# Swin block kernel: reworked PE waits for the q/k and value projections that share the two pst PSUM banks

A Trainium2 kernel in raw Bass, reviewed for correctness before it was run.

## The reference

~~~python
import numpy as np
import jax
import jax.numpy as jnp
def _softmax(x, axis=-1):
    return jax.nn.softmax(x, axis=axis)
def _gelu(x):
    return jax.nn.gelu(x, approximate=True)
def _silu(x):
    return jax.nn.silu(x)
def _sigmoid(x):
    return jax.nn.sigmoid(x)
def _layernorm(x, axis=-1, eps=1e-05):
    m = jnp.mean(x, axis=axis, keepdims=True)
    v = jnp.var(x, axis=axis, keepdims=True)
    return (x - m) / jnp.sqrt(v + eps)
def _scatter_add(tgt, idx, src, axis=0):
    return tgt.at[idx].add(src)
def _segment_sum(src, seg, n):
    return jax.ops.segment_sum(src, seg, n)
kernel_name = 'mk_conv_seq_d1_conv_nhwc128_r4_9134ee'
def setup_inputs(seed: int=0):
    np.random.seed(seed)
    _w = jnp.asarray
    def _rec_inputs():
        import jax
        import jax.numpy as jnp
        _gk = jax.random.key(seed)
        x = -0.000125 + 0.9999 * jax.random.normal(jax.random.fold_in(_gk, 1), (8, 16, 128, 32), jnp.float32)
        return x
    x = _rec_inputs()
    def _L0_conv_setup():
        import jax, jax.numpy as jnp
        import numpy as np
        DIM, HEADS = (32, 4)
        WH, WW = (4, 32)
        SH, SW = (2, 2)
        H, W, B = (16, 128, 8)
        N = WH * WW
        HD = DIM // HEADS
        SCALE = HD ** (-0.5)
        NHW, NWW = (H // WH, W // WW)
        NWIN = NHW * NWW
        def _rel_pos_index():
            coords = np.stack(np.meshgrid(np.arange(WH), np.arange(WW), indexing='ij'))
            flat = coords.reshape(2, -1)
            rel = (flat[:, :, None] - flat[:, None, :]).transpose(1, 2, 0)
            rel[:, :, 0] += WH - 1
            rel[:, :, 1] += WW - 1
            rel[:, :, 0] *= 2 * WW - 1
            return rel.sum(-1)
        def _attn_mask():
            img = np.zeros((H, W))
            cnt = 0
            for h in (slice(0, -WH), slice(-WH, -SH), slice(-SH, None)):
                for w in (slice(0, -WW), slice(-WW, -SW), slice(-SW, None)):
                    img[h, w] = cnt
                    cnt += 1
            mw = img.reshape(NHW, WH, NWW, WW).transpose(0, 2, 1, 3).reshape(-1, N)
            diff = mw[:, None, :] - mw[:, :, None]
            return np.where(diff != 0, -100.0, 0.0).astype(np.float32)
        _RPI = _rel_pos_index()
        _MASK = _attn_mask()
        def _layernorm(x, g, b):
            m = jnp.mean(x, axis=-1, keepdims=True)
            v = jnp.mean(jnp.square(x - m), axis=-1, keepdims=True)
            return (x - m) * jax.lax.rsqrt(v + 1e-05) * g + b
        key = jax.random.key(seed)
        ks = jax.random.split(key, 6)
        s = 0.02
        return {'x': jax.random.normal(ks[0], (B, H, W, DIM), jnp.float32), 'g1': jnp.ones((DIM,), jnp.float32), 'b1': jnp.zeros((DIM,), jnp.float32), 'qkv_w': jax.random.normal(ks[1], (DIM, 3 * DIM), jnp.float32) * s, 'qkv_b': jnp.zeros((3 * DIM,), jnp.float32), 'rpb': jax.random.normal(ks[2], ((2 * WH - 1) * (2 * WW - 1), HEADS), jnp.float32) * s, 'proj_w': jax.random.normal(ks[3], (DIM, DIM), jnp.float32) * s, 'proj_b': jnp.zeros((DIM,), jnp.float32), 'g2': jnp.ones((DIM,), jnp.float32), 'b2': jnp.zeros((DIM,), jnp.float32), 'fc1_w': jax.random.normal(ks[4], (DIM, 4 * DIM), jnp.float32) * s, 'fc1_b': jnp.zeros((4 * DIM,), jnp.float32), 'fc2_w': jax.random.normal(ks[5], (4 * DIM, DIM), jnp.float32) * s, 'fc2_b': jnp.zeros((DIM,), jnp.float32)}
    _L0_conv_all = _L0_conv_setup()
    _L0_conv_in = {k: v for k, v in _L0_conv_all.items() if k in ('g1', 'b1', 'qkv_w', 'qkv_b', 'rpb', 'proj_w', 'proj_b', 'g2', 'b2', 'fc1_w', 'fc1_b', 'fc2_w', 'fc2_b')}
    del _L0_conv_all
    return {'x': x, 'L0_conv_g1': _L0_conv_in['g1'], 'L0_conv_b1': _L0_conv_in['b1'], 'L0_conv_qkv_w': _L0_conv_in['qkv_w'], 'L0_conv_qkv_b': _L0_conv_in['qkv_b'], 'L0_conv_rpb': _L0_conv_in['rpb'], 'L0_conv_proj_w': _L0_conv_in['proj_w'], 'L0_conv_proj_b': _L0_conv_in['proj_b'], 'L0_conv_g2': _L0_conv_in['g2'], 'L0_conv_b2': _L0_conv_in['b2'], 'L0_conv_fc1_w': _L0_conv_in['fc1_w'], 'L0_conv_fc1_b': _L0_conv_in['fc1_b'], 'L0_conv_fc2_w': _L0_conv_in['fc2_w'], 'L0_conv_fc2_b': _L0_conv_in['fc2_b']}
def reference(x, L0_conv_g1, L0_conv_b1, L0_conv_qkv_w, L0_conv_qkv_b, L0_conv_rpb, L0_conv_proj_w, L0_conv_proj_b, L0_conv_g2, L0_conv_b2, L0_conv_fc1_w, L0_conv_fc1_b, L0_conv_fc2_w, L0_conv_fc2_b):
    import jax
    import jax.numpy as jnp
    def _L0_conv_ref(x, g1, b1, qkv_w, qkv_b, rpb, proj_w, proj_b, g2, b2, fc1_w, fc1_b, fc2_w, fc2_b):
        import jax, jax.numpy as jnp
        import numpy as np
        DIM, HEADS = (32, 4)
        WH, WW = (4, 32)
        SH, SW = (2, 2)
        H, W, B = (16, 128, 8)
        N = WH * WW
        HD = DIM // HEADS
        SCALE = HD ** (-0.5)
        NHW, NWW = (H // WH, W // WW)
        NWIN = NHW * NWW
        def _rel_pos_index():
            coords = np.stack(np.meshgrid(np.arange(WH), np.arange(WW), indexing='ij'))
            flat = coords.reshape(2, -1)
            rel = (flat[:, :, None] - flat[:, None, :]).transpose(1, 2, 0)
            rel[:, :, 0] += WH - 1
            rel[:, :, 1] += WW - 1
            rel[:, :, 0] *= 2 * WW - 1
            return rel.sum(-1)
        def _attn_mask():
            img = np.zeros((H, W))
            cnt = 0
            for h in (slice(0, -WH), slice(-WH, -SH), slice(-SH, None)):
                for w in (slice(0, -WW), slice(-WW, -SW), slice(-SW, None)):
                    img[h, w] = cnt
                    cnt += 1
            mw = img.reshape(NHW, WH, NWW, WW).transpose(0, 2, 1, 3).reshape(-1, N)
            diff = mw[:, None, :] - mw[:, :, None]
            return np.where(diff != 0, -100.0, 0.0).astype(np.float32)
        _RPI = _rel_pos_index()
        _MASK = _attn_mask()
        def _layernorm(x, g, b):
            m = jnp.mean(x, axis=-1, keepdims=True)
            v = jnp.mean(jnp.square(x - m), axis=-1, keepdims=True)
            return (x - m) * jax.lax.rsqrt(v + 1e-05) * g + b
        mask = jnp.asarray(_MASK)
        y = _layernorm(x, g1, b1)
        y = jnp.roll(y, (-SH, -SW), axis=(1, 2))
        xw = y.reshape(B, NHW, WH, NWW, WW, DIM).transpose(0, 1, 3, 2, 4, 5)
        xw = xw.reshape(B * NWIN, N, DIM)
        qkv = (xw @ qkv_w + qkv_b).reshape(B * NWIN, N, 3, HEADS, HD)
        qkv = qkv.transpose(2, 0, 3, 1, 4)
        q, k, v = (qkv[0] * SCALE, qkv[1], qkv[2])
        attn = jnp.einsum('bhid,bhjd->bhij', q, k)
        bias = rpb[_RPI.reshape(-1)].reshape(N, N, HEADS).transpose(2, 0, 1)
        attn = attn + bias[None]
        attn = attn.reshape(B, NWIN, HEADS, N, N) + mask[None, :, None]
        attn = jax.nn.softmax(attn.reshape(B * NWIN, HEADS, N, N), axis=-1)
        o = jnp.einsum('bhij,bhjd->bhid', attn, v)
        o = o.transpose(0, 2, 1, 3).reshape(B * NWIN, N, DIM)
        o = o @ proj_w + proj_b
        o = o.reshape(B, NHW, NWW, WH, WW, DIM).transpose(0, 1, 3, 2, 4, 5)
        o = o.reshape(B, H, W, DIM)
        o = jnp.roll(o, (SH, SW), axis=(1, 2))
        x = x + o
        z = _layernorm(x, g2, b2)
        z = jax.nn.gelu(z @ fc1_w + fc1_b, approximate=False) @ fc2_w + fc2_b
        return x + z
    def _gn(v, G=32, eps=1e-05):
        B_, H_, W_, C_ = v.shape
        g = v.reshape(B_, H_, W_, G, C_ // G)
        m = jnp.mean(g, axis=(1, 2, 4), keepdims=True)
        s = jnp.var(g, axis=(1, 2, 4), keepdims=True)
        return ((g - m) / jnp.sqrt(s + eps)).reshape(v.shape)
    def _ln_c(v, eps=1e-06):
        m = jnp.mean(v, axis=-1, keepdims=True)
        s = jnp.var(v, axis=-1, keepdims=True)
        return (v - m) / jnp.sqrt(s + eps)
    def _ln_t(v, eps=1e-05):
        m = jnp.mean(v, axis=-1, keepdims=True)
        s = jnp.var(v, axis=-1, keepdims=True)
        return (v - m) / jnp.sqrt(s + eps)
    def _to_tokens(v):
        B_, H_, W_, C_ = v.shape
        return v.reshape(B_, H_ * W_, C_)
    def _from_tokens(t, like):
        return t.reshape(like.shape)
    x = _L0_conv_ref(x, L0_conv_g1, L0_conv_b1, L0_conv_qkv_w, L0_conv_qkv_b, L0_conv_rpb, L0_conv_proj_w, L0_conv_proj_b, L0_conv_g2, L0_conv_b2, L0_conv_fc1_w, L0_conv_fc1_b, L0_conv_fc2_w, L0_conv_fc2_b)
    return x
_drawn_inputs = setup_inputs
def setup_inputs(seed=0):
    import zlib
    import numpy as np
    out = dict(_drawn_inputs(seed))
    spreads = {'L0_conv_g1': (1.0, 0.6),
     'L0_conv_b1': (0.0, 0.8),
     'L0_conv_qkv_b': (0.0, 0.738),
     'L0_conv_proj_b': (0.0, 0.1),
     'L0_conv_g2': (1.0, 0.6),
     'L0_conv_b2': (0.0, 0.8),
     'L0_conv_fc1_b': (0.0, 0.592),
     'L0_conv_fc2_b': (0.0, 0.1)}
    factors = {'L0_conv_qkv_w': 8.0,
     'L0_conv_rpb': 8.0,
     'L0_conv_proj_w': 6.383,
     'L0_conv_fc1_w': 4.332,
     'L0_conv_fc2_w': 3.306}
    for name, (base, spread) in spreads.items():
        noise = np.random.default_rng([zlib.crc32(name.encode()), seed]).standard_normal(out[name].shape)
        drawn = base * np.exp(spread * noise) if base else spread * noise
        out[name] = jnp.asarray(drawn.astype(out[name].dtype))
    for name, factor in factors.items():
        out[name] = (out[name] * factor).astype(out[name].dtype)
    return out
~~~

## The kernel before

This version failed with a data race:

~~~text
PsumBankConflict: PSUM bank conflict (core 0): Activation READ(pst1) and the earlier PE WRITE(pst1) both use PSUM bank 7, partitions 0-31, and nothing orders them: the earlier instruction is PE instruction #21 and engine Activation is only synchronized with PE instructions through #16. Two engines may not access one 2048-byte PSUM bank within the same 32-partition quadrant at the same time, reads included and whether or not their bytes overlap (here partitions 0-127 on PE and 0-127 on Activation): the bank is one single-ported RAM per partition and the hardware does not arbitrate. On trn2 the NEFF runs to completion and NRT reports TRAINIUM_NC_ERROR_TYPE_PSUM_COLLISION (NRT_EXEC_COMPLETED_WITH_ERR, code 1004), a colliding read can return corrupted data and a colliding Activation or DVE write is mostly dropped; measured for every pairing of a PE write, an Activation read or write and a DVE read or write in one block, clean across quadrants and across banks. Order the two with a semaphore wait, or put them on different banks. (neuron-cc's scheduler fences such pairs, in a pass concourse does not run; Tile serializes the accesses to each PSUM bank.)
Prior Instruction I-2335 :  PE Matmult out=[dt.float32@pst1_set+384:[[512, 128], [1, 128]]] in=[dt.float32@wv_s_set:[[128, 128], [1, 128]], dt.float32@yT_set+384:[[1024, 128], [1, 128]]] start_tensor_calc=True stop_tensor_calc=True tile_size=(128, 128) tile_position=(0, 0)  update:S[vp_done]++1
[cut]
~~~

~~~python
from contextlib import ExitStack
import concourse.bass as bass
from concourse import mybir
B, H, W, C = 8, 16, 128, 32
HEADS, HD = 4, 8
WH, WW, SHIFT = 4, 32, 2
TOK = WH * WW
GW = W // WW
NG = H // WH
WPI = GW * NG
NWIN = B * WPI
NGRP = B * NG
F = 4 * C
HTOK = HEADS * TOK
IMG = WPI * C
SCALE = HD ** -0.5
EPS = 1e-5
NPART = 3
SLOT_PARTS = ((0, 0, 0, 1, 1, 2), (0, 1, 2, 0, 1, 0))
NSLOT = len(SLOT_PARTS[0])
KROWS = HD * NSLOT
MROWS = 2
HALF = WPI // 2 * TOK
_WIDTHS = dict(g1=1, b1=1, g2=1, b2=1, qkb=1, qks=1, fc1b=1, fc2b=1, colscale=128, wqk=256, wv=128,
               ident=128, flip=128, vb=128, wp=128, sel=HEADS * HD + HEADS, pb=C, mask=3 * 128, w1=GW * F, w2=C)
PCOL, _at = {}, 0
for _n, _w in _WIDTHS.items():
    PCOL[_n] = (_at, _at + _w)
    _at += _w
NPCOL = _at
LEAD = 8
HEAD_STEPS = 5
LOOPS = 3
BODY = 2 * WPI
TAIL_STEPS = 5
def swin_kernel(nc, x, params, rel1, rel2, scratch, out):
    fp32, bf16 = mybir.dt.float32, mybir.dt.bfloat16
    ALU, ACT, AX = mybir.AluOpType, mybir.ActivationFunctionType, mybir.AxisListType
    with ExitStack() as ctx:
        def sb(name, shape, dt=fp32):
            return ctx.enter_context(nc.sbuf_tensor(name, shape, dt))
        def sem(name):
            return ctx.enter_context(nc.semaphore(name))
        X = sb("X", [128, NWIN * C])
        par = sb("par", [128, NPCOL])
        def P(name):
            a, b = PCOL[name]
            return par[:, a:b]
        rel_i = sb("rel_i", [128, 4, HTOK])
        rel_j = sb("rel_j", [128, 4, HTOK])
        wqk_c = sb("wqk_c", [128, 256])
        wqk = sb("wqk_s", [128, 256])
        wv = sb("wv_s", [128, 128])
        w1 = sb("w1_s", [128, GW * F])
        b1wide = sb("b1wide", [128, 128])
        qk_bias = sb("qk_bias", [128, 1])
        v_bias = sb("v_bias", [128, 128])
        f_bias = sb("f_bias", [128, 1])
        neghalf, per_channel, eps = sb("neghalf", [128, WPI]), sb("per_channel", [128, WPI]), sb("eps", [128, WPI])
        q_rows = sb("q_rows", [128, 2, HEADS * WPI * TOK], bf16)
        k_rows = sb("k_rows", [128, 2, HEADS * WPI * TOK], bf16)
        parts = sb("parts", [128, 2, NPART, 2 * 512], bf16)
        rest = sb("rest", [128, 2, 512])
        ssum = sb("ssum", [128, WPI])
        mean = sb("mean", [128, WPI])
        vsum = sb("vsum", [128, WPI])
        var = sb("var", [128, WPI])
        rstd = sb("rstd", [128, WPI])
        xc = sb("xc", [128, IMG])
        sq = sb("sq", [128, IMG])
        yn = sb("yn", [128, IMG])
        yT = sb("yT", [128, 2, 512])
        va = sb("va", [128, 2, WPI * HEADS * 32])
        s1sb = sb("s1sb", [128, 4, HTOK])
        negm = sb("negm", [128, 2, HEADS * GW])
        m_hi = sb("m_hi", [HEADS * GW, 2, 128], bf16)
        m_mid = sb("m_mid", [HEADS * GW, 2, 128], bf16)
        prob = sb("prob", [128, 4, HTOK])
        oT = sb("oT", [128, 2, 512])
        rec = sb("rec", [128, GW * HEADS])
        onorm = sb("onorm", [128, 128])
        onT = sb("onT", [128, 128])
        hT = sb("hT", [128, 8, 512])
        zT = sb("zT", [128, 2, 512])
        mT2 = sb("mT2", [128, 512])
        res = sb("res", [128, 2, IMG])
        def bank(name):
            return ctx.enter_context(nc.psum_tensor(name, [128, 512], fp32))
        ps1 = [bank("ps1a"), bank("ps1b")]
        ps2 = [bank("ps2a"), bank("ps2b")]
        pav = bank("pav")
        pch = bank("pch")
        pst = [bank("pst0"), bank("pst1")]
        d_x0, d_xr, d_par, d_rel = sem("d_x0"), sem("d_xr"), sem("d_par"), sem("d_rel")
        d_scr, d_mrow, d_out = sem("d_scr"), sem("d_mrow"), sem("d_out")
        d_qk = [sem("d_qk0"), sem("d_qk1")]
        w_ready, b_ps, b_ready, rel_ready, zero_ready = (sem("w_ready"), sem("b_ps"), sem("b_ready"),
                                                         sem("rel_ready"), sem("zero_ready"))
        credits_ready, rel_ps = sem("credits_ready"), sem("rel_ps")
        sum_done, mean_done, xc_done, sq_done, var_done = (sem("sum_done"), sem("mean_done"), sem("xc_done"),
                                                           sem("sq_done"), sem("var_done"))
        veps_done, rstd_done, yn_done, xpb_done = sem("veps_done"), sem("rstd_done"), sem("yn_done"), sem("xpb_done")
        yTp_done, yT_done, qk_done, hi_done, rest_done = (sem("yTp_done"), sem("yT_done"), sem("qk_done"),
                                                          sem("hi_done"), sem("rest_done"))
        mid_done, lo_done, vp_done, va_done = sem("mid_done"), sem("lo_done"), sem("vp_done"), sem("va_done")
        s1_done, s1_copied, s1_biased, max_done = sem("s1_done"), sem("s1_copied"), sem("s1_biased"), sem("max_done")
        mT_done, mhi_done, mmid_done = sem("mT_done"), sem("mhi_done"), sem("mmid_done")
        s2_done, s2_biased, exp_done, av_done = sem("s2_done"), sem("s2_biased"), sem("exp_done"), sem("av_done")
        oT_done, otok_done, rec_done, on_done = sem("oT_done"), sem("otok_done"), sem("rec_done"), sem("on_done")
        onTp_done, onT_done, proj_done, x2_done = (sem("onTp_done"), sem("onT_done"), sem("proj_done"),
                                                   sem("x2_done"))
        z_done, zTp_done, zT_done, fc1_done, gelu_done = (sem("z_done"), sem("zTp_done"), sem("zT_done"),
                                                          sem("fc1_done"), sem("gelu_done"))
        fc2_done, mT2_done, mlp_done, res_done = sem("fc2_done"), sem("mT2_done"), sem("mlp_done"), sem("res_done")
        sum2_done, mean2_done, xc2_done, sq2_done, var2_done = (sem("sum2_done"), sem("mean2_done"),
                                                                sem("xc2_done"), sem("sq2_done"), sem("var2_done"))
        veps2_done, rstd2_done = sem("veps2_done"), sem("rstd2_done")
        CREDIT = {s1_copied: 2, max_done: 4, s2_biased: 2, av_done: 4, s2_done: 2 * WPI, mT_done: 2,
                  d_scr: 2 * 192, d_mrow: 2 * 32, d_qk[0]: 2 * 32, d_qk[1]: 2 * 32, lo_done: 2,
                  rest_done: 2, va_done: 2, oT_done: 1, otok_done: 2, x2_done: 1, mmid_done: 0,
                  yn_done: 0, yTp_done: 2, vp_done: 2,
                  zTp_done: 1, zT_done: 1, gelu_done: 4, fc2_done: 2, mT2_done: 1, res_done: 1, mlp_done: 1,
                  d_out: 32}
        def after(eng, s, count):
            if isinstance(count, int) and count <= 0:
                return
            eng.wait_ge(s, count + CREDIT.get(s, 0))
        def after_all(eng, *waits):
            values = [c + CREDIT.get(s, 0) for s, c in waits]
            values = [v if isinstance(v, int) else eng.to_reg(v) for v in values]
            for (s, c), v in zip(waits, values):
                if not isinstance(c, int) or c > 0:
                    eng.wait_ge(s, v)
        block = ctx.enter_context(nc.Block())
        def live(it, index, n):
            return not isinstance(it, int) or 0 <= index < n
        def drive(eng, step):
            for j in range(HEAD_STEPS):
                step(0, j)
            with eng.Fori(0, LOOPS) as it:
                for j in range(HEAD_STEPS, HEAD_STEPS + BODY):
                    step(it, j)
            for j in range(HEAD_STEPS + LOOPS * BODY, NWIN + TAIL_STEPS):
                step(0, j)
        def img_cols(it, b):
            return bass.ds(it * (2 * IMG) + b * IMG, IMG)
        def win_col(jw):
            g, wx = (jw // GW) % NG, jw % GW
            return wx * NG * TOK + g * TOK
        def kind(jw):
            return 2 * ((jw // GW) % NG == NG - 1) + (jw % GW == GW - 1)
        @block.sync
        def _(sp):
            sp.dma_start(X[:, 0:IMG], x[:, 0:IMG]).then_inc(d_x0, 16)
            sp.dma_start(par[:, 0:PCOL["wp"][0]], params[:, 0:PCOL["wp"][0]]).then_inc(d_par, 16)
            sp.dma_start(par[:, PCOL["wp"][0]:], params[:, PCOL["wp"][0]:]).then_inc(d_par, 16)
            sp.dma_start(X[:, IMG:], x[:, IMG:]).then_inc(d_xr, 16)
            for t, src in enumerate((rel1, rel2)):
                for y in range(WH):
                    runs = bass.AP(src.tensor, (y * HEADS * WH) * (2 * WW - 1),
                                   [[1, WW], [2 * WW - 1, HEADS * WH], [1, WW]])
                    sp.dma_start(s1sb[WW * y:WW * (y + 1), t, :].rearrange("p (a c) -> p a c", c=WW),
                                 runs).then_inc(d_rel, 16)
            sp.wait_ge(credits_ready, 1)
            def scatter_parts(it, b):
                after_all(sp, (lo_done, it * 4 + 2 * (b + 1)),
                          (d_qk[0], it * 64 + 32 * (b - 1)), (d_qk[1], it * 64 + 32 * (b - 1)))
                for qk in range(2):
                    for w in range(2):
                        rows = slice(64 * w + 32 * qk, 64 * w + 32 * qk + 32)
                        for a, z in ((0, 3), (3, 5), (5, 6)):
                            if qk:
                                src = parts[rows, b % 2, 0:z - a, :]
                            else:
                                one = SLOT_PARTS[0][a]
                                src = parts[rows, b % 2, one:one + 1, :].to_broadcast([32, z - a, 2 * 512])
                            sp.dma_start(scratch[b % 2, qk, :, a:z, w, :], src).then_inc(d_scr, 16)
            def gather_rows(it, b):
                after_all(sp, (d_scr, it * 384 + 192 * (b + 1)),
                          (s2_done, it * 32 + 16 * (b - 1)))
                for w in range(2):
                    for qk, rows in enumerate((q_rows, k_rows)):
                        dst = rows[0:KROWS, b % 2, :].rearrange("p (h w n) -> p h w n", h=HEADS, w=2)[:, :, w, :]
                        src = scratch[b % 2, qk].rearrange("(h d) s w n -> (d s) h w n", h=HEADS)[:, :, w, :]
                        sp.dma_start(dst, src).then_inc(d_qk[w], 16)
            scatter_parts(0, 0)
            gather_rows(0, 0)
            scatter_parts(0, 1)
            with sp.Fori(0, LOOPS) as it:
                for b in range(2):
                    gather_rows(it, b + 1)
                    scatter_parts(it, b + 2)
            gather_rows(0, 7)
            def store(it, b):
                after(sp, res_done, it * 2 + b + 1)
                sp.dma_start(out[:, bass.ds(it * (2 * IMG) + b * IMG, IMG)], res[:, b % 2, :]).then_inc(d_out, 16)
            with sp.Fori(0, B // 2) as it:
                for b in range(2):
                    store(it, b)
            after(sp, d_out, 16 * B)
        @block.gpsimd
        def _(pool):
            for s, n in CREDIT.items():
                if n:
                    pool.sem_inc(s, n)
            pool.sem_inc(credits_ready, 5)
            for t, v in ((neghalf, -0.5), (per_channel, 1.0 / C), (eps, EPS)):
                pool.memset(t[:], v).then_inc(zero_ready, 1)
            pool.wait_ge(zero_ready, 3)
            pool.memset(k_rows[32:64, 0, :], 1.0).then_inc(zero_ready, 1)
            pool.memset(k_rows[32:64, 1, :], 1.0).then_inc(zero_ready, 1)
            def center(it, b, cnt, s_sum, s_mean, s_xc, s_sq, s_free, free_count):
                xs = X[:, img_cols(it, b)].rearrange("p (w c) -> p w c", c=C)
                v = lambda t: t[:].rearrange("p (w c) -> p w c", c=C)
                pool.wait_ge(s_sum, cnt)
                if s_free is not None:
                    after(pool, s_free, free_count)
                pool.tensor_tensor(mean[:], ssum[:], per_channel[:], ALU.mult).then_inc(s_mean, 1)
                pool.wait_ge(s_mean, cnt)
                pool.tensor_tensor(v(xc), xs, mean[:].unsqueeze(2).to_broadcast([128, WPI, C]),
                                   ALU.subtract).then_inc(s_xc, 1)
                pool.wait_ge(s_xc, cnt)
                pool.tensor_tensor(sq[:], xc[:], xc[:], ALU.mult).then_inc(s_sq, 1)
            def normalise(it, b, cnt, s_var, s_veps, s_rstd, s_y):
                v = lambda t: t[:].rearrange("p (w c) -> p w c", c=C)
                pool.wait_ge(s_var, cnt)
                pool.tensor_tensor(var[:], vsum[:], per_channel[:], ALU.mult).then_inc(s_veps, 1)
                pool.wait_ge(s_veps, 2 * cnt - 1)
                pool.tensor_tensor(var[:], var[:], eps[:], ALU.add).then_inc(s_veps, 1)
                pool.wait_ge(s_veps, 2 * cnt)
                pool.tensor_tensor(rstd[:], var[:], neghalf[:], ALU.pow).then_inc(s_rstd, 1)
                pool.wait_ge(s_rstd, cnt)
                pool.tensor_tensor(v(yn), v(xc), rstd[:].unsqueeze(2).to_broadcast([128, WPI, C]),
                                   ALU.mult).then_inc(s_y, 1)
            def ln1_center(it, b):
                center(it, b, it * 2 + b + 1, sum_done, mean_done, xc_done, sq_done, None, None)
            def ln1_scale(it, b):
                after(pool, yTp_done, it * 2 + b)
                normalise(it, b, it * 2 + b + 1, var_done, veps_done, rstd_done, yn_done)
            def low_part(it, b, p):
                after(pool, mid_done, it * 4 + 2 * b + p + 1)
                pool.tensor_tensor(parts[:, b % 2, 2, 512 * p:512 * (p + 1)], rest[:, p, :],
                                   parts[:, b % 2, 1, 512 * p:512 * (p + 1)], ALU.subtract).then_inc(lo_done, 1)
            def add_proj_bias(it, b):
                xs = X[:, img_cols(it, b)].rearrange("p (w c) -> p w c", c=C)
                pool.tensor_tensor(xs, xs, P("pb").unsqueeze(1).to_broadcast([128, WPI, C]),
                                   ALU.add).then_inc(xpb_done, 1)
            def bias_scores(it, j):
                pool.wait_ge(s1_copied, it * 32 + j + 1 + CREDIT[s1_copied])
                pool.tensor_tensor(s1sb[:, j % 4, :], s1sb[:, j % 4, :], rel_i[:, kind(j), :],
                                   ALU.add).then_inc(s1_biased, 1)
            pool.wait_ge(d_par, 32)
            pool.wait_ge(zero_ready, 5)
            for b in range(2):
                ln1_center(0, b)
                ln1_scale(0, b)
                for p in range(2):
                    low_part(0, b, p)
                if b == 0:
                    add_proj_bias(0, 0)
            pool.wait_ge(rel_ready, 8)
            for j in range(LEAD):
                bias_scores(0, j)
            def step(it, j):
                b, w = j // WPI, j % WPI
                if live(it, j + LEAD, NWIN):
                    bias_scores(it, j + LEAD)
                if w == 3 and live(it, b + 1, B):
                    add_proj_bias(it, b + 1)
                if w == 6 and live(it, b + 2, B):
                    ln1_center(it, b + 2)
                if w == 8 and live(it, b + 2, B):
                    ln1_scale(it, b + 2)
                if w in (12, 13) and live(it, b + 2, B):
                    low_part(it, b + 2, w - 12)
            drive(pool, step)
            with pool.Fori(0, B // 2) as it:
                for b in range(2):
                    cnt = it * 2 + b + 1
                    center(it, b, cnt, sum2_done, mean2_done, xc2_done, sq2_done, None, None)
                    after(pool, zTp_done, it * 2 + b)
                    normalise(it, b, cnt, var2_done, veps2_done, rstd2_done, z_done)
        @block.vector
        def _(dve):
            dve.memset(va[:], 0.0).then_inc(w_ready, 1)
            dve.wait_ge(w_ready, 1)
            dve.memset(va[:].rearrange("p a (n c) -> p (a n) c", c=32)[:, :, HD:HD + 1], 1.0).then_inc(w_ready, 1)
            dve.wait_ge(d_par, 32)
            dve.tensor_tensor(wqk_c[:].rearrange("p (a n) -> p a n", a=2), P("wqk").rearrange("p (a n) -> p a n", a=2),
                              P("colscale").unsqueeze(1).to_broadcast([128, 2, 128]), ALU.mult).then_inc(w_ready, 1)
            dve.tensor_copy(b1wide[:], P("b1").to_broadcast([128, 128])).then_inc(w_ready, 1)
            dve.tensor_scalar(wv[:], P("wv"), P("g1"), None, ALU.mult).then_inc(w_ready, 1)
            dve.wait_ge(w_ready, 5)
            dve.tensor_scalar(wqk[:], wqk_c[:], P("g1"), None, ALU.mult).then_inc(w_ready, 1)
            dve.wait_ge(d_x0, 16)
            def sums(it, b, s):
                dve.tensor_reduce(ssum[:], X[:, img_cols(it, b)].rearrange("p (w c) -> p w c", c=C),
                                  AX.X, ALU.add).then_inc(s, 1)
            def square_sums(cnt, s_in, s_out):
                dve.wait_ge(s_in, cnt)
                dve.tensor_reduce(vsum[:], sq[:].rearrange("p (w c) -> p w c", c=C), AX.X, ALU.add).then_inc(s_out, 1)
            sums(0, 0, sum_done)
            dve.tensor_scalar(w1[:], P("w1"), P("g2"), None, ALU.mult).then_inc(w_ready, 1)
            dve.wait_ge(b_ps, 1)
            dve.scalar_tensor_tensor(qk_bias[:], P("qkb"), P("qks"), pst[0][:, 0:1], ALU.mult,
                                     ALU.add).then_inc(b_ready, 1)
            dve.tensor_tensor(v_bias[:], pst[0][:, 128:256], P("vb"), ALU.add).then_inc(b_ready, 1)
            dve.tensor_tensor(f_bias[:], pst[0][:, 256:257], P("fc1b"), ALU.add).then_inc(b_ready, 1)
            def remainder(it, b, p):
                after(dve, lo_done, it * 4 + 2 * (b - 1) + p + 1)
                dve.wait_ge(hi_done, it * 4 + 2 * b + p + 1)
                dve.scalar_tensor_tensor(rest[:, p, :], pst[1 - p][:], qk_bias[:],
                                         parts[:, b % 2, 0, 512 * p:512 * (p + 1)], ALU.add,
                                         ALU.subtract).then_inc(rest_done, 1)
            def values(it, b):
                dve.wait_ge(vp_done, it * 2 + b + 1 + CREDIT[vp_done])
                after(dve, av_done, it * 32 + 16 * (b - 1))
                dve.tensor_tensor(
                    va[:, b % 2, :].rearrange("p (g n c) -> p g n c", g=NG, c=32)[:, :, :, 0:HD],
                    pst[1][:].rearrange("p (g n c) -> p g n c", g=NG, c=HD),
                    v_bias[:].rearrange("p (n c) -> p n c", c=HD).unsqueeze(1).to_broadcast([128, NG, GW * HEADS, HD]),
                    ALU.add).then_inc(va_done, 1)
            def row_max(it, j):
                if j % GW == 0:
                    after(dve, mT_done, it * 8 + j // GW - 1)
                dve.wait_ge(s1_biased, it * 32 + j + 1)
                dve.tensor_reduce(negm[:, (j // GW) % 2, :].rearrange("p (h w) -> p h w", h=HEADS)[:, :, j % GW],
                                  s1sb[:, j % 4, :].rearrange("p (h n) -> p h n", h=HEADS), AX.X, ALU.max,
                                  negate=True).then_inc(max_done, 1)
            def max_parts(it, k):
                after(dve, mT_done, it * 8 + k + 1)
                after(dve, d_mrow, it * 256 + 32 * (k - 1))
                t = pch[0:HEADS * GW, 0:128]
                dve.tensor_copy(m_hi[:, k % 2, :], t).then_inc(mhi_done, 1)
                dve.wait_ge(mhi_done, it * 8 + k + 1)
                dve.tensor_tensor(m_mid[:, k % 2, :], t, m_hi[:, k % 2, :], ALU.subtract).then_inc(mmid_done, 1)
            for b in range(2):
                if b:
                    dve.wait_ge(d_xr, 16)
                    dve.wait_ge(xc_done, 1)
                    sums(0, 1, sum_done)
                square_sums(b + 1, sq_done, var_done)
                for p in range(2):
                    remainder(0, b, p)
            for t, dst in enumerate((rel_i, rel_j)):
                dve.wait_ge(rel_ps, t + 1)
                dve.tensor_copy(dst[:, 0, :], ps2[t][:]).then_inc(rel_ready, 1)
                for m in range(3):
                    a = PCOL["mask"][0] + 128 * m
                    dve.tensor_tensor(dst[:, m + 1, :].rearrange("p (h n) -> p h n", h=HEADS),
                                      ps2[t][:].rearrange("p (h n) -> p h n", h=HEADS),
                                      par[:, a:a + 128].unsqueeze(1).to_broadcast([128, HEADS, 128]),
                                      ALU.add).then_inc(rel_ready, 1)
            values(0, 0)
            for j in range(LEAD - 1):
                row_max(0, j)
                if j == 4:
                    max_parts(0, 0)
            def step(it, j):
                b, w, k, i = j // WPI, j % WPI, j // GW, j % GW
                if live(it, j, NWIN):
                    dve.wait_ge(s2_done, it * 32 + j + 1 + CREDIT[s2_done])
                    after(dve, av_done, it * 32 + j - 3)
                    dve.tensor_tensor(prob[:, j % 4, :], ps2[j % 2][:], rel_j[:, kind(j), :],
                                      ALU.add).then_inc(s2_biased, 1)
                if live(it, j + LEAD - 1, NWIN):
                    row_max(it, j + LEAD - 1)
                if w == 4 and live(it, b + 1, B):
                    values(it, b + 1)
                if w == 5 and live(it, b + 2, B):
                    sums(it, b + 2, sum_done)
                if w == 7 and live(it, b + 2, B):
                    square_sums(it * 2 + b + 3, sq_done, var_done)
                if w in (11, 12) and live(it, b + 2, B):
                    remainder(it, b + 2, w - 11)
                if i == 0 and live(it, k - 2, NGRP):
                    dve.wait_ge(proj_done, it * 8 + k - 1)
                    dve.wait_ge(xpb_done, it * 2 + (k - 2) // NG + 1)
                    xs = X[:, bass.ds(it * (2 * IMG) + (k - 2) * GW * C, GW * C)]
                    dve.tensor_tensor(xs, xs, pch[:, 0:128], ALU.add).then_inc(x2_done, 1)
                if i == 1 and live(it, k + 1, NGRP):
                    max_parts(it, k + 1)
                if i == 2 and live(it, k - 1, NGRP):
                    after(dve, otok_done, it * 8 + k)
                    o = pch[:, 0:256].rearrange("p (w n) -> p w n", w=GW)
                    dve.reciprocal(rec[:].rearrange("p (w h) -> p w h", w=GW),
                                   o[:, :, HEADS * HD:HEADS * HD + HEADS]).then_inc(rec_done, 1)
                    dve.wait_ge(rec_done, it * 8 + k)
                    dve.tensor_tensor(onorm[:].rearrange("p (w h d) -> p w h d", w=GW, h=HEADS),
                                      o[:, :, 0:HEADS * HD].rearrange("p w (h d) -> p w h d", h=HEADS),
                                      rec[:].rearrange("p (w h) -> p w h", w=GW).unsqueeze(3)
                                      .to_broadcast([128, GW, HEADS, HD]), ALU.mult).then_inc(on_done, 1)
            drive(dve, step)
            dve.wait_ge(yn_done, B)
            def ln2_sums(it, b):
                cnt = it * 2 + b
                after(dve, x2_done, it * 8 + NG * (b + 1))
                dve.wait_ge(var2_done, cnt) if not isinstance(cnt, int) or cnt else None
                sums(it, b, sum2_done)
                square_sums(cnt + 1, sq2_done, var2_done)
            def mlp_out(it, b):
                after(dve, fc2_done, it * 2 + b + 1)
                after(dve, mlp_done, it * 2 + b)
                dve.tensor_scalar(mT2[:], pav[:], P("fc2b"), None, ALU.add).then_inc(mT2_done, 1)
            def add_residual(it, b):
                dve.wait_ge(mlp_done, it * 2 + b + 1 + CREDIT[mlp_done])
                after(dve, d_out, it * 32 + 16 * (b - 1))
                dve.tensor_tensor(res[:, b % 2, :], pch[:], X[:, img_cols(it, b)], ALU.add).then_inc(res_done, 1)
            ln2_sums(0, 0)
            ln2_sums(0, 1)
            mlp_out(0, 0)
            with dve.Fori(0, LOOPS) as it:
                for b in range(2):
                    ln2_sums(it, b + 2)
                    add_residual(it, b)
                    mlp_out(it, b + 1)
            add_residual(0, 6)
            mlp_out(0, 7)
            add_residual(0, 7)
        @block.scalar
        def _(act):
            act.wait_ge(credits_ready, 2)
            def copy_yT(it, b):
                act.wait_ge(yTp_done, it * 2 + b + 1 + CREDIT[yTp_done])
                after(act, vp_done, it * 2 + b - 1)
                act.activation(yT[:, b % 2, :], pst[0][:], ACT.Copy).then_inc(yT_done, 1)
            def high_part(it, b, p):
                act.wait_ge(qk_done, it * 4 + 2 * b + p + 1)
                after(act, d_scr, it * 384 + 192 * (b - 1))
                act.activation(parts[:, b % 2, 0, 512 * p:512 * (p + 1)], pst[1 - p][:], ACT.Identity,
                               bias=qk_bias[:]).then_inc(hi_done, 1)
            def middle_part(it, b, p):
                act.wait_ge(rest_done, it * 4 + 2 * b + p + 1 + CREDIT[rest_done])
                act.activation(parts[:, b % 2, 1, 512 * p:512 * (p + 1)], rest[:, p, :],
                               ACT.Copy).then_inc(mid_done, 1)
            def copy_s1(it, j):
                act.wait_ge(s1_done, it * 32 + j + 1)
                after(act, max_done, it * 32 + j - 3)
                act.activation(s1sb[:, j % 4, :], ps1[j % 2][:], ACT.Copy).then_inc(s1_copied, 1)
            def send_max(it, k):
                act.wait_ge(mmid_done, it * 8 + k + 1)
                g = k % NG
                for r, t in enumerate((m_hi, m_mid)):
                    dst = q_rows[KROWS + r:KROWS + r + 1, (k // NG) % 2, :] \
                        .rearrange("p (a g n) -> p a g n", g=NG, n=TOK)[:, :, g, :]
                    act.dma_start(dst, t[:, k % 2, :]).then_inc(d_mrow, 16)
            act.wait_ge(b_ready, 3)
            act.wait_ge(rel_ps, 2)
            for b in range(2):
                copy_yT(0, b)
                for p in range(2):
                    high_part(0, b, p)
                for p in range(2):
                    middle_part(0, b, p)
            for j in range(LEAD):
                copy_s1(0, j)
                if j == 6:
                    send_max(0, 0)
            def step(it, j):
                b, w, k, i = j // WPI, j % WPI, j // GW, j % GW
                if live(it, j + LEAD, NWIN):
                    copy_s1(it, j + LEAD)
                if i == 1 and live(it, k - 1, NGRP):
                    act.wait_ge(av_done, it * 32 + GW * k + CREDIT[av_done])
                    after(act, otok_done, it * 8 + k - 2)
                    act.activation(oT[:, (k - 1) % 2, :], pav[:], ACT.Copy).then_inc(oT_done, 1)
                if i == 2 and live(it, k + 1, NGRP):
                    send_max(it, k + 1)
                if live(it, j, NWIN):
                    act.wait_ge(s2_biased, it * 32 + j + 1 + CREDIT[s2_biased])
                    act.activation(prob[:, j % 4, :], prob[:, j % 4, :], ACT.Exp).then_inc(exp_done, 1)
                if i == 3 and live(it, k - 1, NGRP):
                    act.wait_ge(onTp_done, it * 8 + k)
                    act.activation(onT[:], pch[:, 0:128], ACT.Copy).then_inc(onT_done, 1)
                if w == 10 and live(it, b + 2, B):
                    copy_yT(it, b + 2)
                if w in (11, 12) and live(it, b + 2, B):
                    high_part(it, b + 2, w - 11)
                if w in (12, 13) and live(it, b + 2, B):
                    middle_part(it, b + 2, w - 12)
            drive(act, step)
            def copy_zT(it, b):
                act.wait_ge(zTp_done, it * 2 + b + 1 + CREDIT[zTp_done])
                act.activation(zT[:, b % 2, :], pst[0][:], ACT.Copy).then_inc(zT_done, 1)
            def gelu(it, b, w):
                act.wait_ge(fc1_done, it * 8 + 4 * b + w + 1)
                after(act, fc2_done, it * 2 + b - 1)
                act.activation(hT[:, 4 * (b % 2) + w, :], (ps1 + ps2)[w][:], ACT.Gelu,
                               bias=f_bias[:]).then_inc(gelu_done, 1)
            copy_zT(0, 0)
            with act.Fori(0, LOOPS) as it:
                for b in range(2):
                    gelu(it, b, 0)
                    gelu(it, b, 1)
                    copy_zT(it, b + 1)
                    gelu(it, b, 2)
                    gelu(it, b, 3)
            for b in (6, 7):
                for w in range(GW):
                    gelu(0, b, w)
                    if w == 1 and b == 6:
                        copy_zT(0, 7)
        @block.tensor
        def _(pe):
            pe.wait_ge(credits_ready, 3)
            pe.wait_ge(w_ready, 5)
            pe.matmul(pst[0][:, 0:1], wqk_c[:, 0:128], P("b1"), start=True, stop=True)
            pe.matmul(pst[0][:, 128:256], b1wide[:], P("wv"), start=True, stop=True)
            pe.matmul(pst[0][:, 256:257], P("w1")[:, 0:128], P("b2"), start=True, stop=True).then_inc(b_ps, 1)
            def transpose_y(it, b):
                after(pe, rest_done, it * 4 + 2 * b)
                pe.wait_ge(yn_done, it * 2 + b + 1)
                for g in range(NG):
                    mm = pe.transpose(pst[0][:, 128 * g:128 * (g + 1)], yn[:, 128 * g:128 * (g + 1)], P("ident"))
                mm.then_inc(yTp_done, 1)
            def project_qk(it, b, p):
                if p == 0:
                    after(pe, va_done, it * 2 + b - 1)
                pe.wait_ge(yT_done, it * 2 + b + 1)
                pe.matmul(pst[1 - p][:], wqk[:, 128 * p:128 * (p + 1)], yT[:, b % 2, :], start=True,
                          stop=True).then_inc(qk_done, 1)
            def project_v(it, b):
                after(pe, rest_done, it * 4 + 2 * b + 2)
                for g in range(NG):
                    mm = pe.matmul(pst[1][:, 128 * g:128 * (g + 1)], yT[:, b % 2, 128 * g:128 * (g + 1)], wv[:],
                                   start=True, stop=True)
                mm.then_inc(vp_done, 1)
            def s1(it, j):
                if (j // GW) % NG == 0 and j % 2 == 0:
                    w = (j % GW) // 2
                    after(pe, d_qk[w], it * 64 + 32 * (j // WPI + 1))
                after(pe, s1_copied, it * 32 + j - 1)
                c = win_col(j)
                for h in range(HEADS):
                    a = HALF * 2 * h + c
                    mm = pe.matmul(ps1[j % 2][:, 128 * h:128 * (h + 1)],
                                   q_rows[0:KROWS, (j // WPI) % 2, a:a + TOK],
                                   k_rows[0:KROWS, (j // WPI) % 2, a:a + TOK], start=True, stop=True)
                mm.then_inc(s1_done, 1)
            def s2(it, j):
                if j % GW == 0:
                    after(pe, d_mrow, it * 256 + 32 * (j // GW + 1))
                after(pe, s2_biased, it * 32 + j - 1)
                c = win_col(j)
                for h in range(HEADS):
                    a = HALF * 2 * h + c
                    mm = pe.matmul(ps2[j % 2][:, 128 * h:128 * (h + 1)],
                                   k_rows[0:KROWS + MROWS, (j // WPI) % 2, a:a + TOK],
                                   q_rows[0:KROWS + MROWS, (j // WPI) % 2, a:a + TOK], start=True, stop=True)
                mm.then_inc(s2_done, 1)
            def av(it, j):
                k, i = j // GW, j % GW
                if i == 0:
                    after(pe, oT_done, it * 8 + k)
                    if (k % NG) == 0:
                        after(pe, va_done, it * 2 + k // NG + 1)
                pe.wait_ge(exp_done, it * 32 + j + 1)
                for h in range(HEADS):
                    a = ((j % WPI) * HEADS + h) * 32
                    mm = pe.matmul(pav[32 * h:32 * (h + 1), 128 * i:128 * (i + 1)],
                                   va[:, (j // WPI) % 2, a:a + 32], prob[:, j % 4, 128 * h:128 * (h + 1)],
                                   start=True, stop=True)
                mm.then_inc(av_done, 1)
            def transpose_max(it, k):
                after(pe, x2_done, it * 8 + k - 2)
                pe.wait_ge(max_done, it * 32 + GW * (k + 1) + CREDIT[max_done])
                pe.transpose(pch[0:HEADS * GW, 0:128], negm[:, k % 2, :], P("ident")).then_inc(mT_done, 1)
            pe.wait_ge(w_ready, 6)
            pe.wait_ge(b_ready, 3)
            pe.wait_ge(d_par, 32)
            pe.wait_ge(d_rel, 8 * 16)
            for t in range(2):
                pe.matmul(ps2[t][:], P("flip"), s1sb[:, t, :], start=True, stop=True).then_inc(rel_ps, 1)
            for b in range(2):
                transpose_y(0, b)
                for p in range(2):
                    project_qk(0, b, p)
            project_v(0, 0)
            for j in range(LEAD):
                s1(0, j)
                if j == 5:
                    transpose_max(0, 0)
            def step(it, j):
                b, w, k, i = j // WPI, j % WPI, j // GW, j % GW
                if live(it, j + LEAD, NWIN):
                    s1(it, j + LEAD)
                if live(it, j, NWIN):
                    s2(it, j)
                if i == 0 and live(it, k - 2, NGRP):
                    pe.wait_ge(onT_done, it * 8 + k - 1)
                    pe.matmul(pch[:, 0:128], onT[:], P("wp"), start=True, stop=True).then_inc(proj_done, 1)
                if i == 1 and live(it, k + 1, NGRP):
                    transpose_max(it, k + 1)
                if i == 2 and live(it, k - 1, NGRP):
                    pe.wait_ge(oT_done, it * 8 + k + CREDIT[oT_done])
                    pe.wait_ge(mmid_done, it * 8 + k + 2 if not isinstance(it, int) else min(k + 2, NGRP))
                    after(pe, x2_done, it * 8 + k - 1)
                    for u in range(GW):
                        mm = pe.matmul(pch[:, 64 * u:64 * u + HEADS * HD + HEADS],
                                       oT[:, (k - 1) % 2, 128 * u:128 * (u + 1)], P("sel"), start=True, stop=True)
                    mm.then_inc(otok_done, 1)
                if i == 3 and live(it, k - 1, NGRP):
                    pe.wait_ge(on_done, it * 8 + k)
                    pe.transpose(pch[:, 0:128], onorm[:], P("ident")).then_inc(onTp_done, 1)
                if w == 4 and live(it, b + 1, B):
                    project_v(it, b + 1)
                if w == 9 and live(it, b + 2, B):
                    transpose_y(it, b + 2)
                if w in (10, 11) and live(it, b + 2, B):
                    project_qk(it, b + 2, w - 10)
                if live(it, j - 1, NWIN):
                    av(it, j - 1)
            drive(pe, step)
            after(pe, x2_done, NGRP)
            def transpose_z(it, b):
                after(pe, zT_done, it * 2 + b)
                pe.wait_ge(z_done, it * 2 + b + 1)
                for g in range(NG):
                    mm = pe.transpose(pst[0][:, 128 * g:128 * (g + 1)], yn[:, 128 * g:128 * (g + 1)], P("ident"))
                mm.then_inc(zTp_done, 1)
            def fc1(it, b, w):
                if w == 0:
                    pe.wait_ge(zT_done, it * 2 + b + 1 + CREDIT[zT_done])
                after(pe, gelu_done, it * 8 + 4 * (b - 1) + w + 1)
                pe.matmul((ps1 + ps2)[w][:], w1[:, F * w:F * (w + 1)], zT[:, b % 2, :], start=True,
                          stop=True).then_inc(fc1_done, 1)
            def fc2(it, b):
                after(pe, gelu_done, it * 8 + 4 * (b + 1))
                after(pe, mT2_done, it * 2 + b)
                for w in range(GW):
                    mm = pe.matmul(pav[32 * w:32 * (w + 1), :], P("w2"), hT[:, 4 * (b % 2) + w, :], start=True,
                                   stop=True)
                mm.then_inc(fc2_done, 1)
            def transpose_out(it, b):
                after(pe, mT2_done, it * 2 + b + 1)
                after(pe, res_done, it * 2 + b)
                for g in range(NG):
                    mm = pe.transpose(pch[:, 128 * g:128 * (g + 1)], mT2[:, 128 * g:128 * (g + 1)], P("ident"))
                mm.then_inc(mlp_done, 1)
            def image(it, b, first=False, last=False):
                fc1(it, b, 0)
                fc1(it, b, 1)
                if not first:
                    fc2(it, b - 1)
                if not last:
                    transpose_z(it, b + 1)
                fc1(it, b, 2)
                if not first:
                    transpose_out(it, b - 1)
                fc1(it, b, 3)
            transpose_z(0, 0)
            image(0, 0, first=True)
            with pe.Fori(0, LOOPS) as it:
                for b in (1, 2):
                    image(it, b)
            image(0, 7, last=True)
            fc2(0, 7)
            transpose_out(0, 7)
def _to_tokens(x):
    import numpy as np
    x = np.roll(x, (-SHIFT, -SHIFT), axis=(1, 2))
    x = x.reshape(B, NG, WH, GW, WW, C).transpose(2, 4, 0, 1, 3, 5)
    return np.ascontiguousarray(x.reshape(TOK, NWIN * C))
def _from_tokens(y):
    import numpy as np
    y = y.reshape(WH, WW, B, NG, GW, C).transpose(2, 3, 0, 4, 1, 5).reshape(B, H, W, C)
    return np.ascontiguousarray(np.roll(y, (SHIFT, SHIFT), axis=(1, 2)))
def _masks():
    import numpy as np
    y, x = np.divmod(np.arange(TOK), WW)
    below, right = (y >= WH - SHIFT).astype(int), (x >= WW - SHIFT).astype(int)
    return [np.where(r[:, None] != r[None, :], -100.0, 0.0).astype(np.float32)
            for r in (right, below, 2 * below + right)]
def _pack(p):
    import numpy as np
    a = np.zeros((128, NPCOL), np.float32)
    def put(name, v):
        lo, hi = PCOL[name]
        a[:, lo:hi] = v
    for n, k in (("g1", "g1"), ("b1", "b1"), ("g2", "g2"), ("b2", "b2"), ("fc2b", "fc2_b")):
        put(n, np.tile(p[k], GW)[:, None])
    put("fc1b", p["fc1_b"][:, None])
    put("qkb", np.tile(p["qkv_b"][0:2 * C], 2)[:, None])
    scale = np.tile(np.repeat([SCALE, 1.0], C), 2).astype(np.float32)
    put("qks", scale[:, None])
    put("colscale", scale[None, :])
    put("vb", np.tile(p["qkv_b"][2 * C:], GW)[None, :])
    put("pb", p["proj_b"][None, :])
    put("ident", np.eye(128, dtype=np.float32))
    put("flip", np.kron(np.eye(WH, dtype=np.float32), np.eye(WW, dtype=np.float32)[::-1]))
    put("mask", np.concatenate(_masks(), 1))
    put("w2", p["fc2_w"])
    wqk, wv, wp = (a[:, PCOL[n][0]:PCOL[n][1]] for n in ("wqk", "wv", "wp"))
    w1, sel = (a[:, PCOL[n][0]:PCOL[n][1]] for n in ("w1", "sel"))
    for w in range(GW):
        rows = slice(C * w, C * (w + 1))
        half, half_w = w % 2, w // 2
        wqk[rows, 128 * half + 64 * half_w:128 * half + 64 * half_w + 64] = p["qkv_w"][:, 0:2 * C]
        wv[rows, C * w:C * (w + 1)] = p["qkv_w"][:, 2 * C:]
        wp[rows, C * w:C * (w + 1)] = p["proj_w"]
        w1[rows, F * w:F * (w + 1)] = p["fc1_w"]
    for h in range(HEADS):
        for d in range(HD):
            sel[32 * h + d, HD * h + d] = 1.0
        sel[32 * h + HD, HEADS * HD + h] = 1.0
    return a
def _runs(rpb):
    import numpy as np
    t = rpb.T.reshape(HEADS, 2 * WH - 1, 2 * WW - 1)
    return [np.ascontiguousarray(np.stack([s[:, WH - 1 - y:2 * WH - 1 - y, :] for y in range(WH)]))
            for s in (t[:, ::-1, ::-1], t)]
def kernel(**inputs):
    import numpy as np
    import concourse.bacc as bacc
    from concourse.bass_utils import run_bass_kernel_spmd
    p = {k.removeprefix("L0_conv_"): np.asarray(v) for k, v in inputs.items()}
    rel_i, rel_j = _runs(p["rpb"])
    arrays = {"x_tok": _to_tokens(p["x"]), "params": _pack(p), "rel_i_runs": rel_i, "rel_j_runs": rel_j}
    nc = bacc.Bacc("TRN2", target_bir_lowering=False, num_devices=1)
    ins = [nc.dram_tensor(k, v.shape, mybir.dt.float32, kind="ExternalInput").ap() for k, v in arrays.items()]
    scratch = nc.dram_tensor("slots", (2, 2, C, NSLOT, 2, HALF), mybir.dt.bfloat16, kind="Internal").ap()
    out = nc.dram_tensor("y_tok", (TOK, NWIN * C), mybir.dt.float32, kind="ExternalOutput").ap()
    swin_kernel(nc, *ins, scratch, out)
    r = run_bass_kernel_spmd(nc, [arrays], core_ids=[0])
    return _from_tokens(r.results[0]["y_tok"])
~~~

## The change

The change orders the projections that take turns in `pst[0]` and `pst[1]`. `project_qk` now takes the number of value evacuations that must precede it, and it also waits for the previous image's first remainder. `project_v` takes the number of remainder halves to wait for, so the prologue call can wait for both preloaded images. Each q/k or value projection then starts only after ScalarE and VectorE have finished with the bank.

~~~diff
--- before.py
+++ after.py
@@ -512,16 +512,17 @@
                 pe.wait_ge(yn_done, it * 2 + b + 1)
                 for g in range(NG):
                     mm = pe.transpose(pst[0][:, 128 * g:128 * (g + 1)], yn[:, 128 * g:128 * (g + 1)], P("ident"))
                 mm.then_inc(yTp_done, 1)
-            def project_qk(it, b, p):
+            def project_qk(it, b, p, values):
                 if p == 0:
-                    after(pe, va_done, it * 2 + b - 1)
+                    after(pe, va_done, values)
+                    after(pe, rest_done, it * 4 + 2 * b - 1)
                 pe.wait_ge(yT_done, it * 2 + b + 1)
                 pe.matmul(pst[1 - p][:], wqk[:, 128 * p:128 * (p + 1)], yT[:, b % 2, :], start=True,
                           stop=True).then_inc(qk_done, 1)
-            def project_v(it, b):
-                after(pe, rest_done, it * 4 + 2 * b + 2)
+            def project_v(it, b, halves):
+                after(pe, rest_done, halves)
                 for g in range(NG):
                     mm = pe.matmul(pst[1][:, 128 * g:128 * (g + 1)], yT[:, b % 2, 128 * g:128 * (g + 1)], wv[:],
                                    start=True, stop=True)
                 mm.then_inc(vp_done, 1)
@@ -573,10 +574,10 @@
                 pe.matmul(ps2[t][:], P("flip"), s1sb[:, t, :], start=True, stop=True).then_inc(rel_ps, 1)
             for b in range(2):
                 transpose_y(0, b)
                 for p in range(2):
-                    project_qk(0, b, p)
-            project_v(0, 0)
+                    project_qk(0, b, p, 0)
+            project_v(0, 0, 4)
             for j in range(LEAD):
                 s1(0, j)
                 if j == 5:
                     transpose_max(0, 0)
@@ -602,13 +603,13 @@
                 if i == 3 and live(it, k - 1, NGRP):
                     pe.wait_ge(on_done, it * 8 + k)
                     pe.transpose(pch[:, 0:128], onorm[:], P("ident")).then_inc(onTp_done, 1)
                 if w == 4 and live(it, b + 1, B):
-                    project_v(it, b + 1)
+                    project_v(it, b + 1, it * 4 + 2 * b + 4)
                 if w == 9 and live(it, b + 2, B):
                     transpose_y(it, b + 2)
                 if w in (10, 11) and live(it, b + 2, B):
-                    project_qk(it, b + 2, w - 10)
+                    project_qk(it, b + 2, w - 10, it * 2 + b + 2)
                 if live(it, j - 1, NWIN):
                     av(it, j - 1)
             drive(pe, step)
             after(pe, x2_done, NGRP)
~~~

## The check

The check is the build for the chip, then a run in the instruction-level simulator with its race detector on. The run must end, and the outputs must be finite and agree with the reference within bounds. The ways it can end:

A. it passes
B. a data race: two accesses to the same memory (SBUF, PSUM or DRAM) that nothing orders, a PSUM bank conflict among them
C. a semaphore race: a wait that different increments can meet, or an increment or clear that is not ordered with a wait and can change what the wait sees
D. deadlock or hang: instructions wait on each other for ever, whether the build finds the cycle, the simulator stops, or the run times out
E. NaN or inf turns up in an output or on the way
F. wrong values: finite, but they differ from the reference by more than the check allows
G. a read of memory that was never written or still holds another tile's data, or an access out of bounds
H. the build refuses the kernel: no space, an operand or instruction that the hardware rules do not allow, or a check of the builder such as low-precision accumulation
I. the chip stops the program with an error

## The review, before the run

The reported conflict is `high_part(0,1,0)` on Activation against `project_v(0,0)` on PE. By the time of that value projection, PE had already put image 1's first q/k half into `pst[1]`. The old wait covered only image 0's two remainders.

**`pst[1]`, prologue.** The order is qk(0,p0), qk(1,p0), v(0).
- qk(1,p0) waits for `rest_done` count 1, and `transpose_y(0,1)` has already waited for 2.
- `project_v(0, 0, 4)` waits for 4+2 credits. That covers all four remainders, each behind `hi_done`, so both Activation reads and DVE reads are finished.
- v(1) at j=4 waits only for `rest_done` 4. `values(0,0)` is ordered through `av(0,0)` at j=1, which waits for `va_done` 1+2.

**`pst[1]`, steady state.**
- v(b+1) at w=4 needs remainders through image b+1, so the count is 2b+4, as passed.
- qk(b+2,p0) at w=10 follows v(b+1), so it needs b+2 evacuations. The call passes `it * 2 + b + 2`; the old expression gave b+1, one short.
- Its `rest_done` count is 2(b+2)-1 = 2b+3, exactly remainder (b+1, p0).
- The last loop trip reaches v(7) at global j=100. No further qk is live in the tail.

**`pst[0]`.** `transpose_y` waits for all earlier remainders, qk p=1 waits for `yT_done`, and the bias reads are closed by `b_ready` 3. `transpose_z(0,0)` follows `z_done`, which comes after DVE's whole main loop.

**Deadlock.**
- `project_v(0,0,4)` needs remainder(0,1,1). That needs hi 4, qk 4 and lo 2, none of which needs v(0).
- In the loop, the `va_done` wait at w=10 needs DVE's w=4 step, which needs nothing later than PE's w=4 step.
- The w=5 to w=13 chain (sums, center, square sums, scale, transpose, yT, qk, hi, rest, mid, lo) always points to an earlier step, or earlier in the same step.

**Other PSUM banks.**
- `pch` runs proj, x2, transpose_max, max_parts, otok, onorm, onTp, onT. Each link has a wait (`x2_done`, `mmid_done`, `on_done`, `onT_done`). At j=1, transpose_max(1) is covered by `s2(0,0)` having waited for `d_mrow`.
- `ps1`, `ps2` and `pav` have reuse distances matching `s1_copied` j-1, `s2_biased` j-1 and `oT_done` k.
- The MLP phase reuses all of these behind `after(pe, x2_done, NGRP)`.

**SBUF reuse.**
- `yT`: `vp_done` b-1.
- `rest`: previous `lo_done`.
- `parts`: `d_scr`.
- `va`: `av_done`.
- `prob`: `av_done` j-3.
- `s1sb`: `max_done` j-3.
- `q_rows`/`k_rows`: `s2_done`.

All counts check with `it` scaled by 2 images, 8 groups and 32 windows.

**Credits.** Every raw `wait_ge` on a credited semaphore adds `CREDIT[...]`. Engines pass `credits_ready`, or wait behind PE through `b_ps`, before incrementing one.

**Build.** All callers pass the new arguments, and the expressions have the same form as existing ones.

**Numerics.** Scale and gain folding, the masks, the max rows and the six bf16 part products are unchanged and agree with the reference. `k_rows` 48 and 49 are set to 1 before use, and `va` is zeroed.

**Least trusted: shared DMA semaphores.**
- `add_residual(b)` waits for `d_out` 16(b-1) while store(b-1) may be in flight beside store(b-2).
- SP waits for no `d_qk` count between gather(0) and gather(1), yet the prologue's s1(0,0) waits for `d_qk[0]` 32. In time, the whole of scatter(1) lies between them.
- The Trainium skill's DMA page warns that two in-flight DMAs sharing one semaphore can satisfy a wait early. Both uses stay on one queue, predate this change, and should have separated completions in the simulated schedule.
- `d_scr` and `d_mrow` were checked and are genuinely serialised. Later `d_qk` counts are ordered through `lo_done`, then `s1_copied`, then PE's own `d_qk` wait.

No unordered pair remains around the edited banks.

Chances: A 0.74, B 0.08, C 0.07, D 0.03, E 0.01, F 0.04, G 0.01, H 0.01, I 0.01.

Forecast: A

## The result

The version failed with a semaphore race.

~~~text
SemaphoreRace: DVE (I-3947) waits for semaphore $106 d_out >= 48, which can be met by SP (I-189) (incremented it to 48) and also by SP (I-197) (incremented it to 64): on hardware the wait may pass after either.
~~~

## The repair

A later version passed the same check. Against the failing version:

~~~diff
--- before.py
+++ after.py
@@ -92,7 +92,7 @@
         pch = bank("pch")
         pst = [bank("pst0"), bank("pst1")]
         d_x0, d_xr, d_par, d_rel = sem("d_x0"), sem("d_xr"), sem("d_par"), sem("d_rel")
-        d_scr, d_mrow, d_out = sem("d_scr"), sem("d_mrow"), sem("d_out")
+        d_scr, d_mrow, d_out = sem("d_scr"), sem("d_mrow"), [sem("d_out0"), sem("d_out1")]
         d_qk = [sem("d_qk0"), sem("d_qk1")]
         w_ready, b_ps, b_ready, rel_ready, zero_ready = (sem("w_ready"), sem("b_ps"), sem("b_ready"),
                                                          sem("rel_ready"), sem("zero_ready"))
@@ -120,7 +120,7 @@
                   rest_done: 2, va_done: 2, oT_done: 1, otok_done: 2, x2_done: 1, mmid_done: 0,
                   yn_done: 0, yTp_done: 2, vp_done: 2,
                   zTp_done: 1, zT_done: 1, gelu_done: 4, fc2_done: 2, mT2_done: 1, res_done: 1, mlp_done: 1,
-                  d_out: 32}
+                  d_out[0]: 16, d_out[1]: 16}
         def after(eng, s, count):
             if isinstance(count, int) and count <= 0:
                 return
@@ -193,11 +193,12 @@
             gather_rows(0, 7)
             def store(it, b):
                 after(sp, res_done, it * 2 + b + 1)
-                sp.dma_start(out[:, bass.ds(it * (2 * IMG) + b * IMG, IMG)], res[:, b % 2, :]).then_inc(d_out, 16)
+                sp.dma_start(out[:, bass.ds(it * (2 * IMG) + b * IMG, IMG)], res[:, b % 2, :]).then_inc(d_out[b], 16)
             with sp.Fori(0, B // 2) as it:
                 for b in range(2):
                     store(it, b)
-            after(sp, d_out, 16 * B)
+            for b in range(2):
+                after(sp, d_out[b], 16 * (B // 2))
         @block.gpsimd
         def _(pool):
             for s, n in CREDIT.items():
@@ -404,7 +405,7 @@
                 dve.tensor_scalar(mT2[:], pav[:], P("fc2b"), None, ALU.add).then_inc(mT2_done, 1)
             def add_residual(it, b):
                 dve.wait_ge(mlp_done, it * 2 + b + 1 + CREDIT[mlp_done])
-                after(dve, d_out, it * 32 + 16 * (b - 1))
+                after(dve, d_out[b % 2], it * 16 + 16 * (b // 2))
                 dve.tensor_tensor(res[:, b % 2, :], pch[:], X[:, img_cols(it, b)], ALU.add).then_inc(res_done, 1)
             ln2_sums(0, 0)
             ln2_sums(0, 1)
~~~

## Why

**The lines.** Every store adds to one semaphore: `sp.dma_start(out[:, bass.ds(it * (2 * IMG) + b * IMG, IMG)], res[:, b % 2, :]).then_inc(d_out, 16)`. DVE reuses a `res` slot after `after(dve, d_out, it * 32 + 16 * (b - 1))`. Inside `store`, SP waits only for `res_done`.

**The arithmetic.** `CREDIT` gives `d_out: 32`, and `after` adds it to the count. For image n = 2·it + b, DVE therefore waits for 16(n−1) + 32 = 16n + 16.
- Images 0 and 1 wait for 16 and 32, which the credit alone meets.
- Image 2, the `b` = 0 call on loop trip `it` = 1, waits for 48.
- The calls after the loop wait for 112 and 128, so 48 occurs nowhere else.

**The order of events.** Image 2 reuses `res[:, 0, :]`, so it needs store 0 to be complete.
- In DVE's program order, `add_residual` of image 1 comes before that wait. Its `res_done` increment lets SP issue store 1.
- Nothing makes store 1 wait for store 0, so both can be in flight when DVE reaches the wait.
- From 32, one store brings the semaphore to 48 and the other to 64. In code order these are the tool's I-189 and I-197.
- The count does not say which store finished. If store 1's increments satisfy it, DVE may overwrite a slot that store 0 is still reading. No other wait in `add_residual` covers store 0.

**Relation to the change.** The edited lines, `project_qk` and `project_v`, have no part in this. The `d_out` lines are the same in the version before. That version was stopped at a PSUM conflict in the prologue, so its result said nothing about the output loop. The later version passed with the edited projection waits unchanged, so the check found no fault in those waits.

**The repair.** It is a cure. Each `res` slot gets its own semaphore with a credit of 16, and `store` increments `d_out[b]`.
- `after(dve, d_out[b % 2], it * 16 + 16 * (b // 2))` becomes 16 + 16·(n // 2) with the credit. Image 2 waits for `d_out[0]` at 32, which only store 0 can bring about.
- The next store on that semaphore, store 2, needs the `res_done` that comes after this very wait. At most one store per semaphore is ever outstanding.
- Images 6 and 7 wait for 64, which is the credit plus three stores.
- The final wait is 80 on each semaphore, the credit plus four. It had to be split with the semaphore; the old total of 160 was unambiguous.

Every repaired line belongs to this split. None is unrelated.

**Not settled.** Whether the two stores really overlapped in the simulated run is not shown. By the code, the `gather_rows` calls for images 0 and 1 also share `d_qk`, and SP waits for no `d_qk` count between them. Those lines are untouched and the later version passed; the runs do not show why the checker accepts them.

## On a chip

It could do harm: the Trainium skill's page "DMA: Bandwidth & Descriptors" says that when two DMAs in flight share a semaphore, early engine completions of the later one can satisfy the wait for the earlier one. Here, by the code, DVE could then overwrite `res[:, 0, :]` while a store still reads it, and wrong values could reach `out`. Whether the stores overlap in time on a chip is not shown.

## The review in hindsight

The review found the exact place and named it least trusted: "`add_residual(b)` waits for `d_out` 16(b-1) while store(b-1) may be in flight beside store(b-2)." It even cited the page on shared DMA semaphores. It then set the doubt aside: "Both uses stay on one queue, predate this change, and should have separated completions in the simulated schedule." It gave C 0.07.

None of the three reasons closes the doubt.
- One queue does not by itself settle it: the same skill page says that completion is not FIFO per issuing engine.
- Predating the change proves nothing, because the earlier version stopped at a PSUM conflict in the prologue, long before any store.
- Separate completion times are a guess about timing, whereas the message speaks of which increments can meet the wait.

The code shows that the wait is ambiguous. Image 2's wait is 48, the credit is 32, and two stores of 16 can be outstanding. `store` waits only for `res_done`, so no line orders store 1 after store 0.

The review's work on the edited banks was sound: the later version passed with those lines unchanged.

## What to carry to other kernels

When two DMAs that add to one semaphore can be in flight together, a wait for the first one's count does not identify the first. Give each buffer slot its own semaphore, and check that the next DMA on it cannot be issued until the wait has passed. After a change that removes an early failure, check the later phases too, since a run that stopped in the prologue has cleared nothing beyond it. Close such a doubt with a wait in the code, not with one queue or expected timing.
